# Residual block: gated scan, routed MLP, causal rotary attention, GELU MLP

A Trainium2 kernel in raw Bass, and a series of changes to it. Each change is traced through the code, then its result is given.

The kernel keeps the residual stream `x` in SBUF and passes it through four phases: a gated scan, a routed MLP, 16-head causal attention with rotary embedding, and a GELU MLP. The scan and GELU phases take rows in groups of `WIDE` = 4, with one slot `w` for each row of a group; the attention phase pipelines head pairs, with row `t + 1` started while row `t` finishes. The tensor engine writes the eight PSUM banks, the vector and scalar engines read them, and gpsimd takes elementwise work on SBUF. Most ordering within the phases is by semaphores wrapped in `Signal`: `nth(t, n)` numbers the n-th increment of row or group `t`, and `before(t, n)` equals `nth(t - 1, n)`, the same increment one row or group earlier.

## The inputs

The reference program's inputs, by name, type and shape:

~~~text
L0_attn_x: float32 [16, 256, 128]
L0_attn_Wg: float32 [1, 128]
L0_attn_bg: float32 [1]
L0_attn_Wout: float32 [128, 128]
L0_attn_bout: float32 [128]
L0_ffn_m1: float32 [128, 64]
L0_ffn_m2: float32 [64, 8, 64]
L0_ffn_mb: float32 [8, 64]
L0_ffn_w1: float32 [128, 8, 64]
L0_ffn_w2: float32 [64, 8, 128]
L0_ffn_b2: float32 [128]
L0_c: float32 [16, 128]
L0_wmod: float32 [128, 768]
L1_attn_wq: float32 [1024, 128]
L1_attn_wk: float32 [1024, 128]
L1_attn_wv: float32 [1024, 128]
L1_attn_wo: float32 [128, 1024]
L1_ffn_U1: float32 [128, 32]
L1_ffn_V1: float32 [32, 512]
L1_ffn_b1: float32 [512]
L1_ffn_U2: float32 [512, 32]
L1_ffn_V2: float32 [32, 128]
L1_ffn_b2: float32 [128]
L1_c: float32 [16, 128]
L1_wmod: float32 [128, 768]
~~~

## The kernel

This version passes the check below. Parts that the changes do not touch are left out, as marked.

~~~python
from contextlib import ExitStack
import numpy as np
import concourse.bass as bass
from concourse import mybir
ALU = mybir.AluOpType
ACT = mybir.ActivationFunctionType
AX_X = mybir.AxisListType.X
F32 = mybir.dt.float32
F32R = mybir.dt.float32r
BF16 = mybir.dt.bfloat16
P = 128
B, T, D = 16, 256, 128
NT = T // P
TILES = B * NT
F = 512
FC = F // P
GROUPS, PICK = 8, 64
H, DH = 16, 64
HALF = DH // 2
PAIRS = H // 2
EPS = 1e-5
ROOT_STEPS = 12
ROWS = F + 3 * D
ROWS_SPLIT = 8
SWAP = [(i + 16) % 32 for i in range(32)]
TURN_AT = 2
V_AT = PAIRS - 4
WIDE = 4
class Signal:
    def __init__(self, ctx, nc, name, per_batch):
        self.sem = ctx.enter_context(nc.semaphore(name))
        self.per = per_batch
    def nth(self, t, n):
        return t * self.per + (self.per + n)
    def before(self, t, n):
        return t * self.per + n
def program(nc, a, out):
    ctx = ExitStack()
    with ctx:
        def sb(name, shape, dt=F32):
            return ctx.enter_context(nc.sbuf_tensor(name, shape, dt))
        def sem(name):
            return ctx.enter_context(nc.semaphore(name))
        signals = []
        def sig(name, per):
            signals.append(Signal(ctx, nc, name, per))
            return signals[-1]
        bank = [ctx.enter_context(nc.psum_tensor(f"bank{i}", [P, 512], F32)) for i in range(8)]
# ... lines 49 to 132 left out
        st_v = sem("rstd_vector_step")
        st_s = sem("rstd_root")
        def phase(tag, **counts):
            return {k: sig(f"{tag}_{k}", v) for k, v in counts.items()}
        L1 = phase("scan", xn=WIDE, xT=WIDE, h=WIDE, z=WIDE, g=WIDE, keep=WIDE, gh=WIDE, scanned=WIDE,
                   y=WIDE, gated=WIDE, x=WIDE, stats=WIDE)
        L2 = phase("pick", xn=1, xT=1, h=1, hi=1, lo=1, logits=2, top=2, hits=2, hitsT_ps=1, hitsT=1,
                   first=1, picked=2, hidden=1, hid=2, y=1, gated=1, x=1, stats=1)
        L3 = phase("attn", xn=1, xT=1, h=1, hi=1, lo=1, v_ps=4, v=4, qk_ps=PAIRS, swapped=PAIRS, mul=PAIRS,
                   mul2=PAIRS, rope=PAIRS, s=H, nmax=H, exp=H, inv=H, scaled=H, pT_ps=H, pT=H,
                   oT_ps=PAIRS, oT=PAIRS, y_add=PAIRS, gated=1, x=1, stats=1)
        L3["y"] = L3["y_add"]
        L4 = phase("gelu", xn=WIDE, xT=WIDE, h=WIDE, up=WIDE, act=WIDE * FC, y=WIDE, gated=WIDE, x=WIDE)
        MODS = [(cT, a["cT"]), (wmod, a["wmod"])]
        CONSTS = [
            (ident, a["ident"]), (wg, a["wg"]), (woutT, a["woutT"]), (rows, a["rows"]),
            (m1T, a["m1T"]), (m2, a["m2"]), (u1T, a["u1T"]), (v1, a["v1"]), (u2T, a["u2T"]), (v2, a["v2"]),
            (first, a["first"]), (causal, a["causal"]),
            (w2, a["w2"]), (b1, a["b1"]), (rope_tab, a["rope"]), (woT, a["woT"]),
        ]
        def full(tensor):
            return tensor[tuple(slice(None) for _ in tensor.shape)]
        block = ctx.enter_context(nc.Block())
        @block.sync
        def _(sp):
# ... lines 158 to 171 left out
            with sp.Fori(0, B // WIDE) as t:
                sp.wait_ge(L4["x"].sem, L4["x"].nth(t, WIDE))
                sp.dma_start(out[:, bass.ds(t * (WIDE * NT), WIDE * NT), :],
                             x[:, bass.ds(t * (WIDE * NT), WIDE * NT), :]).then_inc(s_out, 16)
            sp.wait_ge(s_out, 16 * (B // WIDE))
        N_CONST = 16 * (len(CONSTS) + 2)
        def row_tiles(t):
            return x[:, bass.ds(t * NT, NT), :]
        def ahead(t, n):
            return not isinstance(t, int) or t + n < B
        def started(t, n):
            return not isinstance(t, int) or t >= n
        def neighbours(t, p):
            return t + p // PAIRS, p % PAIRS
        @block.vector
        def _(dve):
            dve.memset(ones3[:, :], 1.0).then_inc(pre_v, 1)
            dve.memset(inv[:, :, :], 1.0).then_inc(pre_v, 1)
            dve.wait_ge(pre_s, 1)
            dve.tensor_tensor(silu[:, :, :], cT[:, :, :], silu_e[:, :, :], ALU.mult).then_inc(pre_v, 1)
            dve.wait_ge(s_const, N_CONST)
            for i in range(3):
# ... lines 194 to 209 left out
            def flat(t):
                return t.rearrange("b l k d -> b (l k d)")
# ... lines 212 to 215 left out
            dve.wait_ge(pre_v, 21)
            dve.tensor_tensor(flat(gate_row[:, :, :, :]), flat(gate_a), flat(gate_b), ALU.add).then_inc(pre_v, 1)
            dve.wait_ge(s_x, 32)
            for i in range(TILES):
                dve.bn_stats(stats[:, i, :], x[:, i, :]).then_inc(x_stats, 1)
            dve.wait_ge(x_stats, TILES)
            def finish_rstd(n):
                done = [ROOT_STEPS * n]
                def then(ins, wait=True):
                    ins.then_inc(st_v, 1)
                    done[0] += 1
                    if wait:
                        dve.wait_ge(st_v, done[0])
                then(dve.tensor_tensor(apart[:, :], stats[:, :, 1], stats[:, :, 4], ALU.subtract), False)
                then(dve.tensor_tensor(mean[:, :], stats[:, :, 1], stats[:, :, 4], ALU.add), False)
                then(dve.tensor_tensor(var[:, :], stats[:, :, 2], stats[:, :, 5], ALU.add))
                then(dve.scalar_tensor_tensor(out=apart[:, :], in0=apart[:, :], scalar=0.25, in1=apart[:, :],
                                              op0=ALU.mult, op1=ALU.mult), False)
                then(dve.tensor_scalar(var[:, :], var[:, :], 1.0 / D, EPS, ALU.mult, ALU.add))
                then(dve.tensor_scalar(mean[:, :], mean[:, :], 0.5, None, ALU.mult), False)
                then(dve.tensor_tensor(var[:, :], var[:, :], apart[:, :], ALU.add))
                dve.wait_ge(st_s, n + 1)
                then(dve.reciprocal(rstd[:, :], root[:, :]))
                then(dve.tensor_tensor(newton[:, :], var[:, :], rstd[:, :], ALU.mult))
                then(dve.tensor_tensor(newton[:, :], newton[:, :], rstd[:, :], ALU.mult))
                then(dve.tensor_scalar(newton[:, :], newton[:, :], -0.5, 1.5, ALU.mult, ALU.add))
                then(dve.tensor_tensor(rstd[:, :], rstd[:, :], newton[:, :], ALU.mult))
                assert done[0] == ROOT_STEPS * (n + 1)
            def normalise(S, t, w, row, nth):
                dve.wait_ge(S["xT"].sem, S["xT"].before(t, nth))
                for j in range(NT):
                    i = row * NT + j
                    last = dve.tensor_scalar(
                        xn[:, w, j, :], x[:, bass.ds(i, 1), :].rearrange("p o d -> p (o d)"),
                        mean[:, bass.ds(i, 1)], rstd[:, bass.ds(i, 1)], ALU.subtract, ALU.mult)
                last.then_inc(S["xn"].sem, 1)
            def modulate(S, t, w, row, nth, psum, l, k):
                dve.wait_ge(S["xT"].sem, S["xT"].nth(t, nth))
                dve.tensor_scalar(hT[:, w, :], psum[:, 0:T], modT[:, l, 2 * k + 1, bass.ds(row, 1)],
                                  modT[:, l, 2 * k, bass.ds(row, 1)], ALU.mult, ALU.add).then_inc(S["h"].sem, 1)
            def apply_gate(S, t, w, row, nth, psum, l, k, y=None):
                dve.wait_ge(S["y"].sem, S["y"].nth(t, y or nth))
                gate_bc = gate[:, l, k, bass.ds(row, 1), :].to_broadcast([P, NT, D])
                dve.tensor_tensor(step[:, w, :, :], psum.rearrange("p (j d) -> p j d", j=NT), gate_bc, ALU.mult)\
                   .then_inc(S["gated"].sem, 1)
            def add_step(S, t, w, row, nth):
                dve.wait_ge(S["gated"].sem, S["gated"].nth(t, nth))
                dve.tensor_tensor(row_tiles(row), row_tiles(row), step[:, w, :, :], ALU.add).then_inc(S["x"].sem, 1)
            def new_stats(S, t, row, nth):
                dve.wait_ge(S["x"].sem, S["x"].nth(t, nth))
                for j in range(NT):
                    i = row * NT + j
                    last = dve.bn_stats(stats[:, bass.ds(i, 1), :].rearrange("p o s -> p (o s)"),
                                        x[:, bass.ds(i, 1), :].rearrange("p o d -> p (o d)"))
                last.then_inc(S["stats"].sem, 1)
            def add_gated(S, t, w, row, nth, psum, l, k, with_stats=True, y=None):
                apply_gate(S, t, w, row, nth, psum, l, k, y)
                add_step(S, t, w, row, nth)
                if with_stats:
                    new_stats(S, t, row, nth)
            def scan_ahead(t):
                for w in range(WIDE):
                    normalise(L1, t, w, t * WIDE + w, w + 1)
                for w in range(WIDE):
                    dve.wait_ge(L1["z"].sem, L1["z"].before(t, w + 1))
                    modulate(L1, t, w, t * WIDE + w, w + 1, bank[2 * w + 1], 0, 0)
            def scan_group(t, more):
                for w in range(WIDE):
                    dve.wait_ge(L1["g"].sem, L1["g"].nth(t, w + 1))
                    dve.wait_ge(L1["scanned"].sem, L1["scanned"].before(t, w + 1))
                    dve.tensor_scalar(keep[:, w, :], g[:, w, :], -1.0, 1.0, ALU.mult, ALU.add)\
                       .then_inc(L1["keep"].sem, 1)
                    dve.tensor_tensor(gh[:, w, :], g[:, w, :], hT[:, w, :], ALU.mult).then_inc(L1["gh"].sem, 1)
                    dve.wait_ge(L1["keep"].sem, L1["keep"].nth(t, w + 1))
                    dve.wait_ge(L1["gh"].sem, L1["gh"].nth(t, w + 1))
                    dve.wait_ge(L1["y"].sem, L1["y"].before(t, w + 1))
                    dve.tensor_tensor_scan(scanned[:, w, :], keep[:, w, :], gh[:, w, :], 0.0,
                                           ALU.mult, ALU.add).then_inc(L1["scanned"].sem, 1)
                if more:
                    scan_ahead(t + 1)
                for w in range(WIDE):
                    add_gated(L1, t, w, t * WIDE + w, w + 1, bank[2 * w][:, 0:T], 0, 0)
            finish_rstd(0)
            dve.wait_ge(pre_v, 16)
            scan_ahead(0)
            with dve.Fori(0, B // WIDE - 1) as t:
                scan_group(t, True)
            scan_group(B // WIDE - 1, False)
            dve.wait_ge(L1["stats"].sem, L1["stats"].nth(B // WIDE - 1, WIDE))
            def find_hits(t, j):
                groups = bank[1 + j][:, :].rearrange("p (g k) -> p g k", g=GROUPS)
                dve.wait_ge(L2["logits"].sem, L2["logits"].nth(t, j + 1))
                dve.wait_ge(L2["hitsT_ps"].sem, L2["hitsT_ps"].before(t, 1))
                dve.tensor_reduce(top[:, j, :], groups, AX_X, ALU.max).then_inc(L2["top"].sem, 1)
                dve.wait_ge(L2["top"].sem, L2["top"].nth(t, j + 1))
                dve.tensor_tensor(hits[:, j, :].rearrange("p (g k) -> p g k", g=GROUPS), groups,
                                  top[:, j, :].unsqueeze(2).to_broadcast([P, GROUPS, PICK]),
                                  ALU.is_ge).then_inc(L2["hits"].sem, 1)
            def pick_row(t, par):
# ... lines 315 to 317 left out
                for c2 in range(2):
                    dve.wait_ge(L2["hidden"].sem, L2["hidden"].nth(t, 1))
                    dve.wait_ge(L2["picked"].sem, L2["picked"].nth(t, c2 + 1))
                    if started(t, 2):
                        dve.wait_ge(L2["y"].sem, L2["y"].before(t - 1, 1))
                    dve.scalar_tensor_tensor(
                        out=hid[:, par, 2 * c2:2 * c2 + 2, :].rearrange("p c t -> p (c t)"),
                        in0=bank[6 + c2][:, :], scalar=0.0,
                        in1=picked[:, 2 * c2:2 * c2 + 2, :].rearrange("p c t -> p (c t)"),
                        op0=ALU.max, op1=ALU.mult).then_inc(L2["hid"].sem, 1)
                if ahead(t, 3):
                    normalise(L2, t + 3, 1 - par, t + 3, 1)
# ... lines 330 to 344 left out
            dve.wait_ge(L2["stats"].sem, L2["stats"].nth(B - 1, 1))
            def rotate_ready(t, p):
                dve.wait_ge(L3["qk_ps"].sem, L3["qk_ps"].nth(t, p + 1))
                was = neighbours(t - 1, p + PAIRS - 2)
                dve.wait_ge(L3["rope"].sem, L3["rope"].nth(was[0], was[1] + 1))
            def rotate_swap(t, p):
                dve.stream_shuffle(rope_s[:, p % 2, :], bank[p % 2][:, :], SWAP).then_inc(L3["swapped"].sem, 1)
            def rotate_cos(t, p):
                dve.tensor_tensor(rope_a[:, p % 2, :], bank[p % 2][:, :],
                                  rope_tab[:, 0:2, :].rearrange("p a t -> p (a t)"), ALU.mult)\
                   .then_inc(L3["mul"].sem, 1)
            def row_max(t, h):
                s = bank[2 + h % 2]
                dve.wait_ge(L3["s"].sem, L3["s"].nth(t, h + 1))
                was = t - 1 + (h + H - 4) // H, (h + H - 4) % H
                dve.wait_ge(L3["exp"].sem, L3["exp"].nth(was[0], was[1] + 1))
                dve.tensor_reduce(nmax[:, h % 4, 0:1], s[:, 0:P], AX_X, ALU.max, negate=True)
                dve.tensor_reduce(nmax[:, h % 4, 1:2], s[:, P:3 * P], AX_X, ALU.max, negate=True)\
                   .then_inc(L3["nmax"].sem, 1)
            def divide(t, h, swap=()):
                b = h % 4
                for row, pair in swap:
                    rotate_ready(row, pair)
                dve.wait_ge(L3["exp"].sem, L3["exp"].nth(t, h + 1))
                dve.reciprocal(inv[:, b, :], rsum[:, b, :]).then_inc(L3["inv"].sem, 1)
                for row, pair in swap:
                    rotate_swap(row, pair)
                dve.wait_ge(L3["inv"].sem, L3["inv"].nth(t, h + 1))
                dve.tensor_scalar(probs[:, b, 0:P], probs[:, b, 0:P], inv[:, b, 0:1], None, ALU.mult)
                dve.tensor_scalar(probs[:, b, P:3 * P], probs[:, b, P:3 * P], inv[:, b, 1:2], None, ALU.mult)\
                   .then_inc(L3["scaled"].sem, 1)
            def turn_tiles(t, behind):
                dve.wait_ge(L3["lo"].sem, L3["lo"].before(t, 1))
                dve.wait_ge(L3["xT"].sem, L3["xT"].nth(t, 1))
                if behind:
                    dve.wait_ge(L3["pT"].sem, L3["pT"].nth(t - 1, 2 * TURN_AT + 2))
                for j in range(NT):
                    last = dve.tensor_scalar(hT[:, 0, j * P:(j + 1) * P], bank[4 + j][:, 3 * P:4 * P],
                                             modT[:, 1, 1, bass.ds(t, 1)], modT[:, 1, 0, bass.ds(t, 1)],
                                             ALU.mult, ALU.add)
                last.then_inc(L3["h"].sem, 1)
            def attend_row(t, par, more, start=False):
                def later(n):
                    row, pair = neighbours(t, p + n)
                    return [(row, pair)] if (more if p + n >= PAIRS else not start) else []
                for p in range(PAIRS):
                    for row, pair in later(1):
                        row_max(row, 2 * pair)
                    if not start:
                        for row, pair in later(2):
                            rotate_cos(row, pair)
                    if more and p == TURN_AT - 1:
                        normalise(L3, t + 1, 0, t + 1, 1)
                    for row, pair in later(1):
                        row_max(row, 2 * pair + 1)
                    for row, pair in later(1):
                        divide(row, 2 * pair, later(3))
                        divide(row, 2 * pair + 1)
                    if start and p < PAIRS - 1:
                        for row, pair in later(3):
                            rotate_ready(row, pair)
                            rotate_cos(row, pair)
                            rotate_swap(row, pair)
                    if not start and started(t, 1):
                        if p == 0:
                            apply_gate(L3, t - 1, 0, t - 1, 1, bank[7][:, 0:T], 1, 0, y=PAIRS)
                        if p == 1:
                            add_step(L3, t - 1, 0, t - 1, 1)
                        if p == 3:
                            new_stats(L3, t - 1, t - 1, 1)
                    if more and p == TURN_AT:
                        turn_tiles(t + 1, not start)
# ... lines 417 to 427 left out
            def gelu_ahead(t):
                for w in range(WIDE):
                    normalise(L4, t, w, t * WIDE + w, w + 1)
            def gelu_group(t, more):
                for w in range(WIDE):
                    dve.wait_ge(L4["up"].sem, L4["up"].before(t, w + 1))
                    modulate(L4, t, w, t * WIDE + w, w + 1, bank[4 + w], 1, 1)
                if more:
                    gelu_ahead(t + 1)
                for w in range(WIDE):
                    add_gated(L4, t, w, t * WIDE + w, w + 1, bank[4 + w][:, 0:T], 1, 1, with_stats=False)
            finish_rstd(3)
            gelu_ahead(0)
            with dve.Fori(0, B // WIDE - 1) as t:
                gelu_group(t, True)
            gelu_group(B // WIDE - 1, False)
        @block.scalar
        def _(act):
            for dst, src in CONSTS[len(CONSTS) // 2:]:
                act.dma_start(full(dst), src).then_inc(s_const, 16)
            act.dma_start(bg[:, :], a["bg"].to_broadcast([P, 1])).then_inc(s_const, 16)
            for i in range(2):
                act.dma_start(stage[:, i, :], a["w_attn"][i]).then_inc(s_w[i], 16)
# ... lines 451 to 461 left out
                       .then_inc(pre_s, 1)
            def roots(n):
                act.wait_ge(st_v, ROOT_STEPS * n + 7)
                act.activation(root[:, :], var[:, :], ACT.Sqrt).then_inc(st_s, 1)
            roots(0)
            with act.Fori(0, B // WIDE) as t:
                for w in range(WIDE):
                    act.wait_ge(L1["z"].sem, L1["z"].nth(t, w + 1))
                    act.wait_ge(L1["gh"].sem, L1["gh"].before(t, w + 1))
                    act.activation(g[:, w, :], bank[2 * w + 1][:, 0:T], ACT.Sigmoid, bias=bg[:, 0:1])\
                       .then_inc(L1["g"].sem, 1)
            def modulate_split(t, par):
                act.wait_ge(L2["xT"].sem, L2["xT"].nth(t, 1))
                act.wait_ge(L2["lo"].sem, L2["lo"].before(t, 1))
                act.wait_ge(L2["hidden"].sem, L2["hidden"].before(t - 1, 1))
                shift, scale = modT[:, 0, 2, bass.ds(t, 1)], modT[:, 0, 3, bass.ds(t, 1)]
                act.activation(hT[:, 0, :], bank[0][:, 0:T], ACT.Identity, bias=shift, scale=scale)\
                   .then_inc(L2["h"].sem, 1)
                act.activation(h_hi[:, par, :], bank[0][:, 0:T], ACT.Identity, bias=shift, scale=scale)\
                   .then_inc(L2["hi"].sem, 1)
            def pick_row(t, par):
                act.wait_ge(L2["hitsT_ps"].sem, L2["hitsT_ps"].nth(t, 1))
                act.wait_ge(L2["first"].sem, L2["first"].before(t, 1))
                act.activation(hitsT[:, :, :].rearrange("p c t -> p (c t)"), bank[3][:, :].bitcast(BF16), ACT.Copy)\
                   .then_inc(L2["hitsT"].sem, 1)
                if ahead(t, 2):
                    modulate_split(t + 2, par)
                act.wait_ge(L2["first"].sem, L2["first"].nth(t, 1))
                for c2 in range(2):
                    act.wait_ge(L2["hid"].sem, L2["hid"].before(t, c2 + 1))
                    act.activation(picked[:, 2 * c2:2 * c2 + 2, :].rearrange("p c t -> p (c t)"),
                                   bank[4 + c2][:, :], ACT.Relu).then_inc(L2["picked"].sem, 1)
# ... lines 494 to 504 left out
            def v_out(t, u, par):
                act.wait_ge(L3["v_ps"].sem, L3["v_ps"].nth(t, u + 1))
                act.activation(val[:, par, u // 2, (u % 2) * 512:(u % 2 + 1) * 512], bank[u % 2][:, :], ACT.Copy)\
                   .then_inc(L3["v"].sem, 1)
            def probs_out(t, h):
                act.wait_ge(L3["pT_ps"].sem, L3["pT_ps"].nth(t, h + 1))
                was = neighbours(t - 1, h // 2 + PAIRS - 2)
                act.wait_ge(L3["oT_ps"].sem, L3["oT_ps"].nth(was[0], was[1] + 1))
                act.activation(probsT[:, h % 4, :], bank[4 + h % 2][:, 0:3 * P], ACT.Copy)\
                   .then_inc(L3["pT"].sem, 1)
            def exps(t, h):
                s = bank[2 + h % 2]
                act.wait_ge(L3["nmax"].sem, L3["nmax"].nth(t, h + 1))
                was = t - 1 + (h + H - 4) // H, (h + H - 4) % H
                act.wait_ge(L3["pT_ps"].sem, L3["pT_ps"].nth(was[0], was[1] + 1))
                act.activation(probs[:, h % 4, 0:P], s[:, 0:P], ACT.Exp, bias=nmax[:, h % 4, 0:1],
                               accum_out=rsum[:, h % 4, 0:1])
                act.activation(probs[:, h % 4, P:3 * P], s[:, P:3 * P], ACT.Exp, bias=nmax[:, h % 4, 1:2],
                               accum_out=rsum[:, h % 4, 1:2]).then_inc(L3["exp"].sem, 1)
            def heads_out(t, p):
                act.wait_ge(L3["oT_ps"].sem, L3["oT_ps"].nth(t, p + 1))
                was = neighbours(t - 1, p + PAIRS - 2)
                act.wait_ge(L3["y_add"].sem, L3["y_add"].nth(was[0], was[1] + 1))
                act.activation(oT[:, p % 2, :], bank[6][:, 0:T], ACT.Copy).then_inc(L3["oT"].sem, 1)
            def round_h(t, par):
                act.wait_ge(L3["h"].sem, L3["h"].nth(t, 1))
                act.wait_ge(L3["qk_ps"].sem, L3["qk_ps"].before(t, 1))
                act.activation(h_hi[:, par, :], hT[:, 0, :], ACT.Copy).then_inc(L3["hi"].sem, 1)
            def attend_row(t, par, more, start=False):
                for p in range(PAIRS):
                    if not start:
                        if p >= 1:
                            heads_out(t, p - 1)
                        elif started(t, 1):
                            heads_out(t - 1, PAIRS - 1)
                    for side in range(2):
                        if not start:
                            probs_out(t, 2 * p + side)
                        if not start and p + 1 < PAIRS:
                            exps(t, 2 * p + 2 + side)
                        if more and p == PAIRS - 1:
                            exps(t + 1, side)
                        if more and p == TURN_AT + 1 and side == 0:
                            round_h(t + 1, 1 - par)
                    if more and p >= V_AT:
                        v_out(t + 1, p - V_AT, 1 - par)
# ... lines 551 to 560 left out
            with act.Fori(0, B // WIDE) as t:
                for w in range(WIDE):
                    act.wait_ge(L4["y"].sem, L4["y"].before(t, w + 1))
                    act.wait_ge(L4["up"].sem, L4["up"].nth(t, w + 1))
                    for c in range(FC):
                        act.activation(hid[:, w, c, :], bank[2 * (w % 2) + c // 2][:, (c % 2) * T:(c % 2 + 1) * T],
                                       ACT.Gelu_apprx_tanh, bias=b1[:, c:c + 1]).then_inc(L4["act"].sem, 1)
        @block.gpsimd
        def _(pool):
            pool.wait_ge(s_const, N_CONST)
            pool.tensor_copy(ident_bf[:, :], ident[:, :]).then_inc(w_in_split, 1)
            pool.tensor_copy(first_bf[:, :], first[:, :]).then_inc(w_in_split, 1)
            pool.tensor_copy(causal_bf[:, :], causal[:, :]).then_inc(w_in_split, 1)
            pool.wait_ge(pre_s, 6)
            pool.tensor_copy(w_in_hi[:, :], w_in[:, :]).then_inc(w_in_split, 1)
            pool.wait_ge(w_in_split, 4)
            pool.tensor_tensor(w_in_lo[:, :], w_in[:, :], w_in_hi[:, :].bitcast(F32), ALU.subtract)\
                .then_inc(w_in_split, 1)
            for i in range(3):
                pool.wait_ge(s_w[i % 2], 16 * (i // 2 + 1))
                pool.tensor_copy(w_hi[:, i, :], stage[:, i % 2, :]).then_inc(w_split, 1)
                pool.wait_ge(w_split, 2 * i + 1)
                pool.tensor_tensor(w_lo[:, i, :], stage[:, i % 2, :], w_hi[:, i, :].bitcast(F32),
                                   ALU.subtract).then_inc(w_split, 1)
            with pool.Fori(0, B // 2) as i:
                for par in range(2):
                    t = 2 * i + par
                    pool.wait_ge(L2["hi"].sem, L2["hi"].nth(t, 1))
                    pool.wait_ge(L2["hidden"].sem, L2["hidden"].before(t - 1, 1))
                    pool.tensor_tensor(h_lo[:, par, :], hT[:, 0, :], h_hi[:, par, :].bitcast(F32), ALU.subtract)\
                        .then_inc(L2["lo"].sem, 1)
            def rope(t, p):
                pool.wait_ge(L3["swapped"].sem, L3["swapped"].nth(t, p + 1))
                pool.tensor_tensor(rope_b[:, p % 2, :], rope_s[:, p % 2, :],
                                   rope_tab[:, 2:4, :].rearrange("p a t -> p (a t)"), ALU.mult)\
                    .then_inc(L3["mul2"].sem, 1)
                pool.wait_ge(L3["mul2"].sem, L3["mul2"].nth(t, p + 1))
                pool.wait_ge(L3["mul"].sem, L3["mul"].nth(t, p + 1))
                was = neighbours(t - 1, p + PAIRS - 4)
                pool.wait_ge(L3["s"].sem, L3["s"].nth(was[0], 2 * was[1] + 2))
                pool.tensor_tensor(qk[:, p % 4, :, :].rearrange("p a t -> p (a t)"), rope_a[:, p % 2, :],
                                   rope_b[:, p % 2, :], ALU.add).then_inc(L3["rope"].sem, 1)
            def split_h(t, par):
                pool.wait_ge(L3["h"].sem, L3["h"].nth(t, 1))
                pool.wait_ge(L3["hi"].sem, L3["hi"].nth(t, 1))
                pool.tensor_tensor(h_lo[:, par, :], hT[:, 0, :], h_hi[:, par, :].bitcast(F32), ALU.subtract)\
                    .then_inc(L3["lo"].sem, 1)
            def attend_row(t, par, more, start=False):
                for p in range(PAIRS):
                    if more and p == TURN_AT + 1:
                        split_h(t + 1, 1 - par)
                    if not start and p + 3 < PAIRS:
                        rope(t, p + 3)
                    if more and p + 3 >= PAIRS:
                        rope(t + 1, p + 3 - PAIRS)
# ... lines 616 to 624 left out
        def _(pe):
# ... lines 626 to 654 left out
            def to_d_major(S, t, w, nth, psum):
                pe.wait_ge(S["xn"].sem, S["xn"].nth(t, nth))
                for j in range(NT):
                    last = pe.transpose(psum[:, j * P:(j + 1) * P], xn[:, w, j, :], ident[:, :])
                last.then_inc(S["xT"].sem, 1)
            def bias(psum, k):
                return pe.matmul(psum, ones3[:, :], rows3[:, F + k * D:F + (k + 1) * D], start=False, stop=True)
            def scan_ahead(t):
                for w in range(WIDE):
                    pe.wait_ge(L1["g"].sem, L1["g"].before(t, w + 1))
                    to_d_major(L1, t, w, w + 1, bank[2 * w + 1])
            def scan_group(t, more):
                for w in range(WIDE):
                    pe.wait_ge(L1["h"].sem, L1["h"].nth(t, w + 1))
                    pe.matmul(bank[2 * w + 1][:, 0:T], wg[:, 0:1].to_broadcast([P, P]), hT[:, w, :],
                              start=True, stop=True).then_inc(L1["z"].sem, 1)
                for w in range(WIDE):
                    pe.wait_ge(L1["gated"].sem, L1["gated"].before(t, w + 1))
                    pe.wait_ge(L1["scanned"].sem, L1["scanned"].nth(t, w + 1))
                    for j in range(NT):
                        ps = bank[2 * w][:, j * P:(j + 1) * P]
                        pe.matmul(ps, scanned[:, w, j * P:(j + 1) * P], woutT[:, :], start=True, stop=False)
                        last = bias(ps, 0)
                    last.then_inc(L1["y"].sem, 1)
                if more:
                    scan_ahead(t + 1)
# ... lines 681 to 698 left out
            def find_hidden(t, par):
                pe.wait_ge(L2["hid"].sem, L2["hid"].before(t, 2))
                for c in range(FC):
                    f = slice(F + c * P, F + (c + 1) * P)
                    ps = bank[6 + c // 2][:, (c % 2) * T:(c % 2 + 1) * T]
                    pe.matmul(ps, w_in_hi[:, f], h_hi[:, par, :], start=True, stop=False)
                    pe.matmul(ps, w_in_hi[:, f], h_lo[:, par, :], start=False, stop=False)
                    last = pe.matmul(ps, w_in_lo[:, f], h_hi[:, par, :], start=False, stop=True)
                last.then_inc(L2["hidden"].sem, 1)
            def pick_row(t, par):
                hits_ps = bank[3][:, :].bitcast(BF16)
                pe.wait_ge(L2["hitsT"].sem, L2["hitsT"].before(t, 1))
                for j in range(NT):
                    pe.wait_ge(L2["hits"].sem, L2["hits"].nth(t, j + 1))
# ... lines 713 to 716 left out
                if started(t, 2):
                    pe.wait_ge(L2["gated"].sem, L2["gated"].before(t - 1, 1))
                if ahead(t, 2):
                    to_d_major(L2, t + 2, par, 1, bank[0])
                if ahead(t, 1):
                    find_logits(t + 1, 1 - par)
                pe.wait_ge(L2["hitsT"].sem, L2["hitsT"].nth(t, 1))
                pe.wait_ge(L2["picked"].sem, L2["picked"].before(t, 2))
                for c in range(FC):
                    last = pe.matmul(bank[4 + c // 2][:, (c % 2) * T:(c % 2 + 1) * T], first_bf[:, :],
# ... lines 727 to 732 left out
            def feed_out(t, par, turned):
                turned = turned if ahead(turned, 0) else B - 1
                pe.wait_ge(L2["hi"].sem, L2["hi"].nth(turned, 1))
                pe.wait_ge(L2["hid"].sem, L2["hid"].nth(t, 2))
                for j in range(NT):
                    ps = bank[0][:, j * P:(j + 1) * P]
                    for c in range(FC):
                        pe.matmul(ps, hid[:, par, c, j * P:(j + 1) * P], w2[:, c, :], start=(c == 0), stop=False)
                    last = bias(ps, 1)
                last.then_inc(L2["y"].sem, 1)
# ... lines 743 to 754 left out
            for t in range(B - 4, B):
                pick_row(t, t % 2)
            pe.wait_ge(L2["gated"].sem, L2["gated"].nth(B - 2, 1))
            feed_out(B - 1, 1, B - 1)
            def project_v(t, u, par):
                tok = slice(u // 2 * P, (u // 2 + 1) * P)
                cols = slice((u % 2) * 512, (u % 2 + 1) * 512)
                if u == 0:
                    pe.wait_ge(L3["lo"].sem, L3["lo"].nth(t, 1))
                was = neighbours(t - 1, u + V_AT + 2)
                pe.wait_ge(L3["swapped"].sem, L3["swapped"].nth(was[0], was[1] + 1))
                pe.wait_ge(L3["mul"].sem, L3["mul"].nth(was[0], was[1] + 1))
                ps = bank[u % 2][:, :]
                pe.matmul(ps, h_hi[:, par, tok], w_hi[:, 2, cols], start=True, stop=False)
                pe.matmul(ps, h_hi[:, par, tok], w_lo[:, 2, cols], start=False, stop=False)
                pe.matmul(ps, h_lo[:, par, tok], w_hi[:, 2, cols], start=False, stop=True)\
                  .then_inc(L3["v_ps"].sem, 1)
            def project(t, p, par):
                was = neighbours(t - 1, p + PAIRS - 2)
                pe.wait_ge(L3["swapped"].sem, L3["swapped"].nth(was[0], was[1] + 1))
                pe.wait_ge(L3["mul"].sem, L3["mul"].nth(was[0], was[1] + 1))
                if p < 4:
                    pe.wait_ge(L3["v"].sem, L3["v"].nth(t, p + 1))
                cols = slice(p * P, (p + 1) * P)
                for i in range(2):
                    ps = bank[p % 2][:, i * T:(i + 1) * T]
                    pe.matmul(ps, w_hi[:, i, cols], h_hi[:, par, :], start=True, stop=False)
                    pe.matmul(ps, w_hi[:, i, cols], h_lo[:, par, :], start=False, stop=False)
                    last = pe.matmul(ps, w_lo[:, i, cols], h_hi[:, par, :], start=False, stop=True)
                last.then_inc(L3["qk_ps"].sem, 1)
            def scores(t, h):
                p, side = h // 2, slice((h % 2) * DH, (h % 2 + 1) * DH)
                pe.wait_ge(L3["rope"].sem, L3["rope"].nth(t, p + 1))
                was = t - 1 + (h + H - 2) // H, (h + H - 2) % H
                pe.wait_ge(L3["exp"].sem, L3["exp"].nth(was[0], was[1] + 1))
                s = bank[2 + h % 2]
                q, k = qk[side, p % 4, 0, :], qk[side, p % 4, 1, :]
                pe.matmul(s[:, 0:P], q[:, 0:P], k[:, 0:P], start=True, stop=False)
                pe.matmul(s[:, 0:P], ident_bf[:, :], causal_bf[:, :], start=False, stop=True)
                pe.matmul(s[:, P:3 * P], q[:, P:T], k[:, :], start=True, stop=False)
                pe.matmul(s[:, 2 * P:3 * P], ident_bf[:, :], causal_bf[:, :], start=False, stop=True)\
                  .then_inc(L3["s"].sem, 1)
            def transpose_probs(t, h):
                pe.wait_ge(L3["scaled"].sem, L3["scaled"].nth(t, h + 1))
                was = t - 1 + (h + H - 2) // H, (h + H - 2) % H
                pe.wait_ge(L3["pT"].sem, L3["pT"].nth(was[0], was[1] + 1))
                for blk in range(3):
                    cols = slice(blk * P, (blk + 1) * P)
                    last = pe.transpose(bank[4 + h % 2][:, cols], probs[:, h % 4, cols], ident[:, :])
                last.then_inc(L3["pT_ps"].sem, 1)
            def transpose_tiles(t):
                pe.wait_ge(L3["xn"].sem, L3["xn"].nth(t, 1))
                for j in range(NT):
                    last = pe.transpose(bank[4 + j][:, 3 * P:4 * P], xn[:, 0, j, :], ident[:, :])
                last.then_inc(L3["xT"].sem, 1)
            def weigh(t, p, par):
                if p == 0:
                    pe.wait_ge(L3["v"].sem, L3["v"].nth(t, 4))
                was = neighbours(t - 1, p + PAIRS - 1)
                pe.wait_ge(L3["oT"].sem, L3["oT"].nth(was[0], was[1] + 1))
                pe.wait_ge(L3["pT"].sem, L3["pT"].nth(t, 2 * p + 2))
                for kt in range(NT):
                    for h in (2 * p, 2 * p + 1):
# ... lines 818 to 822 left out
            def project_out(t, p):
                pe.wait_ge(L3["oT"].sem, L3["oT"].nth(t, p + 1))
                if p == 0:
                    pe.wait_ge(L3["gated"].sem, L3["gated"].before(t, 1))
                for j in range(NT):
                    last = pe.matmul(bank[7][:, j * P:(j + 1) * P], oT[:, p % 2, j * P:(j + 1) * P], woT[:, p, :],
                                     start=(p == 0 and j == 0), stop=(p == PAIRS - 1), skip_group_check=True)
                last.then_inc(L3["y_add"].sem, 1)
            def attend_row(t, par, more, start=False):
                for p in range(PAIRS):
                    for side in range(2):
                        if not start and p + 1 < PAIRS:
                            scores(t, 2 * p + 2 + side)
                        if more and p == PAIRS - 1:
                            scores(t + 1, side)
                        if more and p == TURN_AT and side == 0:
                            transpose_tiles(t + 1)
                        if more and p == TURN_AT + 1 and side == 0 and not start:
                            pe.wait_ge(L3["h"].sem, L3["h"].nth(t + 1, 1))
                        if not start:
                            transpose_probs(t, 2 * p + side)
                    if not start and p + 3 < PAIRS:
                        project(t, p + 3, par)
                    if more and p + 3 >= PAIRS:
                        project(t + 1, p + 3 - PAIRS, 1 - par)
                    if more and p >= V_AT:
                        project_v(t + 1, p - V_AT, 1 - par)
                    if not start:
                        if p >= 1:
                            project_out(t, p - 1)
                        elif started(t, 1):
                            project_out(t - 1, PAIRS - 1)
                        weigh(t, p, par)
# ... lines 856 to 865 left out
            def gelu_ahead(t):
                for w in range(WIDE):
                    pe.wait_ge(L4["gated"].sem, L4["gated"].before(t, w + 1))
                    to_d_major(L4, t, w, w + 1, bank[4 + w])
            def up(t, w):
                pe.wait_ge(L4["h"].sem, L4["h"].nth(t, w + 1))
                if w >= 2:
                    pe.wait_ge(L4["act"].sem, L4["act"].nth(t, FC * (w - 1)))
                else:
                    pe.wait_ge(L4["act"].sem, L4["act"].before(t, FC * (w + 3)))
                for c in range(FC):
                    last = pe.matmul(bank[2 * (w % 2) + c // 2][:, (c % 2) * T:(c % 2 + 1) * T],
                                     uv1[:, c * P:(c + 1) * P], hT[:, w, :], start=True, stop=True)
                last.then_inc(L4["up"].sem, 1)
            def down(t, w):
                pe.wait_ge(L4["act"].sem, L4["act"].nth(t, FC * (w + 1)))
                for j in range(NT):
                    ps = bank[4 + w][:, j * P:(j + 1) * P]
                    for c in range(FC):
                        pe.matmul(ps, hid[:, w, c, j * P:(j + 1) * P], uv2[:, c, :], start=(c == 0), stop=False)
                    last = bias(ps, 2)
                last.then_inc(L4["y"].sem, 1)
            pe.wait_ge(L3["gated"].sem, L3["gated"].nth(B - 1, 1))
            with pe.Fori(0, B // WIDE) as t:
                gelu_ahead(t)
# ... lines 891 to 909 left out
def kernel(**inputs):
# ... lines 911 to 915 left out
    def paired(w):
        return w.reshape(H, 2, 2, HALF // 2, D).transpose(0, 2, 1, 3, 4).reshape(H * DH, D)
# ... lines 918 to 941 left out
    args = {k[3:-5]: nc.dram_tensor(k, v.shape, _mybir.dt.from_np(v.dtype), kind="ExternalInput").ap()
            for k, v in arrays.items()}
    out = nc.dram_tensor("out_0_dram", (P, TILES, D), F32, kind="ExternalOutput").ap()
# ... lines 945 to 949 left out
~~~

## The check

Each version is built for the chip and then run in the instruction-level simulator with its race detector on. The run must end, and the outputs must be finite and agree with the reference within bounds. A version can fail by a data race (a PSUM bank conflict among them), a semaphore race, a deadlock, NaN or inf, wrong values, a read of memory that it has not written, or a refusal by the build. The simulator fills memory that was never written with NaN and refuses most reads of bytes that still belong to an earlier tile.

## Change 1, to the kernel above

~~~diff
--- before.py
+++ after.py
@@ -268,16 +268,16 @@
                     last = dve.bn_stats(stats[:, bass.ds(i, 1), :].rearrange("p o s -> p (o s)"),
                                         x[:, bass.ds(i, 1), :].rearrange("p o d -> p (o d)"))
                 last.then_inc(S["stats"].sem, 1)
-            def add_gated(S, t, w, row, nth, psum, l, k, with_stats=True, y=None):
+            def add_gated(S, t, w, row, nth, psum, l, k, y=None):
                 apply_gate(S, t, w, row, nth, psum, l, k, y)
                 add_step(S, t, w, row, nth)
-                if with_stats:
-                    new_stats(S, t, row, nth)
+                new_stats(S, t, row, nth)
             def scan_ahead(t):
                 for w in range(WIDE):
                     normalise(L1, t, w, t * WIDE + w, w + 1)
                 for w in range(WIDE):
                     dve.wait_ge(L1["z"].sem, L1["z"].before(t, w + 1))
+                    dve.wait_ge(L1["gh"].sem, L1["gh"].before(t, w + 1))
                     modulate(L1, t, w, t * WIDE + w, w + 1, bank[2 * w + 1], 0, 0)
             def scan_group(t, more):
                 for w in range(WIDE):
@@ -285,7 +285,6 @@
                     dve.wait_ge(L1["scanned"].sem, L1["scanned"].before(t, w + 1))
                     dve.tensor_scalar(keep[:, w, :], g[:, w, :], -1.0, 1.0, ALU.mult, ALU.add)\
                        .then_inc(L1["keep"].sem, 1)
-                    dve.tensor_tensor(gh[:, w, :], g[:, w, :], hT[:, w, :], ALU.mult).then_inc(L1["gh"].sem, 1)
                     dve.wait_ge(L1["keep"].sem, L1["keep"].nth(t, w + 1))
                     dve.wait_ge(L1["gh"].sem, L1["gh"].nth(t, w + 1))
                     dve.wait_ge(L1["y"].sem, L1["y"].before(t, w + 1))
@@ -294,7 +293,10 @@
                 if more:
                     scan_ahead(t + 1)
                 for w in range(WIDE):
-                    add_gated(L1, t, w, t * WIDE + w, w + 1, bank[2 * w][:, 0:T], 0, 0)
+                    dve.wait_ge(L1["x"].sem, L1["x"].before(t, w + 1))
+                    apply_gate(L1, t, w, t * WIDE + w, w + 1, bank[2 * w][:, 0:T], 0, 0)
+                for w in range(WIDE):
+                    new_stats(L1, t, t * WIDE + w, w + 1)
             finish_rstd(0)
             dve.wait_ge(pre_v, 16)
             scan_ahead(0)
@@ -435,7 +437,9 @@
                 if more:
                     gelu_ahead(t + 1)
                 for w in range(WIDE):
-                    add_gated(L4, t, w, t * WIDE + w, w + 1, bank[4 + w][:, 0:T], 1, 1, with_stats=False)
+                    apply_gate(L4, t, w, t * WIDE + w, w + 1, bank[4 + w][:, 0:T], 1, 1)
+                for w in range(WIDE):
+                    add_step(L4, t, w, t * WIDE + w, w + 1)
             finish_rstd(3)
             gelu_ahead(0)
             with dve.Fori(0, B // WIDE - 1) as t:
@@ -468,6 +472,7 @@
                 for w in range(WIDE):
                     act.wait_ge(L1["z"].sem, L1["z"].nth(t, w + 1))
                     act.wait_ge(L1["gh"].sem, L1["gh"].before(t, w + 1))
+                    act.wait_ge(L1["keep"].sem, L1["keep"].before(t, w + 1))
                     act.activation(g[:, w, :], bank[2 * w + 1][:, 0:T], ACT.Sigmoid, bias=bg[:, 0:1])\
                        .then_inc(L1["g"].sem, 1)
             def modulate_split(t, par):
@@ -582,6 +587,15 @@
                 pool.wait_ge(w_split, 2 * i + 1)
                 pool.tensor_tensor(w_lo[:, i, :], stage[:, i % 2, :], w_hi[:, i, :].bitcast(F32),
                                    ALU.subtract).then_inc(w_split, 1)
+            with pool.Fori(0, B // WIDE) as t:
+                for w in range(WIDE):
+                    pool.wait_ge(L1["g"].sem, L1["g"].nth(t, w + 1))
+                    pool.wait_ge(L1["scanned"].sem, L1["scanned"].before(t, w + 1))
+                    pool.tensor_tensor(gh[:, w, :], g[:, w, :], hT[:, w, :], ALU.mult).then_inc(L1["gh"].sem, 1)
+                for w in range(WIDE):
+                    pool.wait_ge(L1["gated"].sem, L1["gated"].nth(t, w + 1))
+                    row = row_tiles(t * WIDE + w)
+                    pool.tensor_tensor(row, row, step[:, w, :, :], ALU.add).then_inc(L1["x"].sem, 1)
             with pool.Fori(0, B // 2) as i:
                 for par in range(2):
                     t = 2 * i + par
@@ -789,11 +803,11 @@
                 pe.wait_ge(L3["exp"].sem, L3["exp"].nth(was[0], was[1] + 1))
                 s = bank[2 + h % 2]
                 q, k = qk[side, p % 4, 0, :], qk[side, p % 4, 1, :]
-                pe.matmul(s[:, 0:P], q[:, 0:P], k[:, 0:P], start=True, stop=False)
-                pe.matmul(s[:, 0:P], ident_bf[:, :], causal_bf[:, :], start=False, stop=True)
-                pe.matmul(s[:, P:3 * P], q[:, P:T], k[:, :], start=True, stop=False)
-                pe.matmul(s[:, 2 * P:3 * P], ident_bf[:, :], causal_bf[:, :], start=False, stop=True)\
-                  .then_inc(L3["s"].sem, 1)
+                pe.matmul(s[:, 0:P], q[:, 0:P], k[:, 0:P], start=True, stop=False, skip_group_check=True)
+                pe.matmul(s[:, P:3 * P], q[:, P:T], k[:, :], start=True, stop=False, skip_group_check=True)
+                pe.matmul(s[:, 0:4 * P].rearrange("p (b k) -> p b k", b=2)[:, :, 0:P], ident_bf[:, :],
+                          causal_bf[:, :].unsqueeze(1).to_broadcast([P, 2, P]), start=False, stop=True,
+                          skip_group_check=True).then_inc(L3["s"].sem, 1)
             def transpose_probs(t, h):
                 pe.wait_ge(L3["scaled"].sem, L3["scaled"].nth(t, h + 1))
                 was = t - 1 + (h + H - 2) // H, (h + H - 2) % H
~~~

The change moves the scan phase's `gh` product and residual add to the gpsimd engine, splits the gelu phase's gating and adding into two loops, and has `scores` add both causal masks with one strided matmul. Two things are to be checked: whether every access to `hT`, `g`, `step` and `x` stays ordered across engines, and whether the mask matmul adds to the scores in `s[:, 0:P]`.

The gpsimd `gh` product waits for `L1["g"].nth(t, w + 1)`; behind that `g` stand `z` and `h`, so `hT[:, w, :]` is written. The vector engine waits for `gh.nth(t, w + 1)` for all four `w` before `scan_ahead(t + 1)` rewrites `hT`. ACT rewrites `g` after `gh.before` and `keep.before`, its two readers. `step` is rewritten after `x.before`; the gpsimd add waits on `gated`, and `new_stats` on `x`. In the gelu phase each `add_step` waits on `gated`. These accesses are ordered.

In `scores` the first matmul writes columns 0–127 with `start=True`. The second, into `s[:, P:3 * P]` of the same bank, also has `start=True`. The Trainium skill's page "PSUM — Partial Sum Buffer" states that such a matmul clears the `has_written` bits, not the data, of the whole bank on the quadrants it writes. Both write 128 partitions, so the bits of columns 0–127 are clear again.

The mask matmul names columns 0–127 and 256–383 with `start=False`. It adds on 256–383. On 0–127 it overwrites, so the first 128 queries of every head lose their scores and keep only the mask.

Verdict: it gives wrong values.

Result: the version gave wrong values.

~~~text
output 0 (16, 256, 128): relative error 8.221e-02 (under 2e-2 is asked for); farthest at (13, 2, 95): -2.5559630393981934 for -1.1955304145812988
~~~

## Change 2, to the kernel above

~~~diff
--- before.py
+++ after.py
@@ -139,7 +139,7 @@
         L2 = phase("pick", xn=1, xT=1, h=1, hi=1, lo=1, logits=2, top=2, hits=2, hitsT_ps=1, hitsT=1,
                    first=1, picked=2, hidden=1, hid=2, y=1, gated=1, x=1, stats=1)
         L3 = phase("attn", xn=1, xT=1, h=1, hi=1, lo=1, v_ps=4, v=4, qk_ps=PAIRS, swapped=PAIRS, mul=PAIRS,
-                   mul2=PAIRS, rope=PAIRS, s=H, nmax=H, exp=H, inv=H, scaled=H, pT_ps=H, pT=H,
+                   mul2=PAIRS, rope=PAIRS, s=H, nmax=H, exp=H, inv=PAIRS, scaled=H, pT_ps=H, pT=H,
                    oT_ps=PAIRS, oT=PAIRS, y_add=PAIRS, gated=1, x=1, stats=1)
         L3["y"] = L3["y_add"]
         L4 = phase("gelu", xn=WIDE, xT=WIDE, h=WIDE, up=WIDE, act=WIDE * FC, y=WIDE, gated=WIDE, x=WIDE)
@@ -361,18 +361,20 @@
                 dve.tensor_reduce(nmax[:, h % 4, 0:1], s[:, 0:P], AX_X, ALU.max, negate=True)
                 dve.tensor_reduce(nmax[:, h % 4, 1:2], s[:, P:3 * P], AX_X, ALU.max, negate=True)\
                    .then_inc(L3["nmax"].sem, 1)
-            def divide(t, h, swap=()):
-                b = h % 4
-                for row, pair in swap:
-                    rotate_ready(row, pair)
-                dve.wait_ge(L3["exp"].sem, L3["exp"].nth(t, h + 1))
-                dve.reciprocal(inv[:, b, :], rsum[:, b, :]).then_inc(L3["inv"].sem, 1)
-                for row, pair in swap:
-                    rotate_swap(row, pair)
-                dve.wait_ge(L3["inv"].sem, L3["inv"].nth(t, h + 1))
-                dve.tensor_scalar(probs[:, b, 0:P], probs[:, b, 0:P], inv[:, b, 0:1], None, ALU.mult)
-                dve.tensor_scalar(probs[:, b, P:3 * P], probs[:, b, P:3 * P], inv[:, b, 1:2], None, ALU.mult)\
-                   .then_inc(L3["scaled"].sem, 1)
+            def divide(t, p, swap):
+                pair = slice(2 * p % 4, 2 * p % 4 + 2)
+                for row, other in swap:
+                    rotate_ready(row, other)
+                dve.wait_ge(L3["exp"].sem, L3["exp"].nth(t, 2 * p + 2))
+                dve.reciprocal(inv[:, pair, :], rsum[:, pair, :]).then_inc(L3["inv"].sem, 1)
+                for row, other in swap:
+                    rotate_swap(row, other)
+                dve.wait_ge(L3["inv"].sem, L3["inv"].nth(t, p + 1))
+                for h in (2 * p, 2 * p + 1):
+                    b = h % 4
+                    dve.tensor_scalar(probs[:, b, 0:P], probs[:, b, 0:P], inv[:, b, 0:1], None, ALU.mult)
+                    dve.tensor_scalar(probs[:, b, P:3 * P], probs[:, b, P:3 * P], inv[:, b, 1:2], None, ALU.mult)\
+                       .then_inc(L3["scaled"].sem, 1)
             def turn_tiles(t, behind):
                 dve.wait_ge(L3["lo"].sem, L3["lo"].before(t, 1))
                 dve.wait_ge(L3["xT"].sem, L3["xT"].nth(t, 1))
@@ -398,8 +400,7 @@
                     for row, pair in later(1):
                         row_max(row, 2 * pair + 1)
                     for row, pair in later(1):
-                        divide(row, 2 * pair, later(3))
-                        divide(row, 2 * pair + 1)
+                        divide(row, pair, later(3))
                     if start and p < PAIRS - 1:
                         for row, pair in later(3):
                             rotate_ready(row, pair)
@@ -762,7 +763,6 @@
                 if u == 0:
                     pe.wait_ge(L3["lo"].sem, L3["lo"].nth(t, 1))
                 was = neighbours(t - 1, u + V_AT + 2)
-                pe.wait_ge(L3["swapped"].sem, L3["swapped"].nth(was[0], was[1] + 1))
                 pe.wait_ge(L3["mul"].sem, L3["mul"].nth(was[0], was[1] + 1))
                 ps = bank[u % 2][:, :]
                 pe.matmul(ps, h_hi[:, par, tok], w_hi[:, 2, cols], start=True, stop=False)
~~~

The change makes `divide` handle a pair of heads with one reciprocal and one `inv` increment, and drops the wait on `swapped` from `project_v`. Two things are to be checked: whether the paired waits on `exp` and `inv` cover both heads' `rsum` and `inv` slots, and whether each `project_v` write to `bank[u % 2]` follows the `rotate_swap` read of that bank, in the `start` pass too.

`divide(t, p, swap)` waits for `exp.nth(t, 2 * p + 2)`, the later head's `exps`, and ACT runs the heads in order, so both `rsum` slots of `pair` are written. One reciprocal fills both `inv` slots with one increment; eight pairs match `inv=PAIRS`, and the wait for `nth(t, p + 1)` precedes all four scalings. The pairing holds.

`project_v` writes `bank[u % 2]` and now waits for that bank's vector reads only through `mul`. In later rows `rotate_swap` of a pair runs in iteration pair - 3 and `rotate_cos` in pair - 2, so `mul` comes second. The `start` branch calls `rotate_cos(row, pair)` before `rotate_swap(row, pair)` for pairs 0 and 1 of the first row.

For row 0, `u` = 2 gives `was` = (0, 0), so the tensor engine waits for `mul` at 8 + 1 = 9. The cosine product of pair 0 supplies it, and `stream_shuffle` then still reads `bank[0]`. The waits of `project(0, 0)` and `project(0, 1)` name pairs 6 and 7 of the row before, so nothing orders the matmul into `bank[0]` after that read. `u` = 3 repeats this on `bank[1]`, later in the queue. The two engines collide in `bank[0]`.

Verdict: it fails with a data race.

Result: the version failed with a data race.

~~~text
PsumBankConflict: PSUM bank conflict (core 0): PE WRITE(bank0) and the earlier DVE READ(bank0) both use PSUM bank 0, partitions 0-31, and nothing orders them: the earlier instruction is DVE instruction #448 and engine PE is only synchronized with DVE instructions through #447. Two engines may not access one 2048-byte PSUM bank within the same 32-partition quadrant at the same time, reads included and whether or not their bytes overlap (here partitions 0-127 on DVE and 0-127 on PE): the bank is one single-ported RAM per partition and the hardware does not arbitrate. On trn2 the NEFF runs to completion and NRT reports TRAINIUM_NC_ERROR_TYPE_PSUM_COLLISION (NRT_EXEC_COMPLETED_WITH_ERR, code 1004), a colliding read can return corrupted data and a colliding Activation or DVE write is mostly dropped; measured for every pairing of a PE write, an Activation read or write and a DVE read or write in one block, clean across quadrants and across banks. Order the two with a semaphore wait, or put them on different banks. (neuron-cc's scheduler fences such pairs, in a pass concourse does not run; Tile serializes the accesses to each PSUM bank.)
[cut]
~~~

## Change 3, to the kernel above

~~~diff
--- before.py
+++ after.py
@@ -789,11 +789,11 @@
                 pe.wait_ge(L3["exp"].sem, L3["exp"].nth(was[0], was[1] + 1))
                 s = bank[2 + h % 2]
                 q, k = qk[side, p % 4, 0, :], qk[side, p % 4, 1, :]
-                pe.matmul(s[:, 0:P], q[:, 0:P], k[:, 0:P], start=True, stop=False)
-                pe.matmul(s[:, 0:P], ident_bf[:, :], causal_bf[:, :], start=False, stop=True)
-                pe.matmul(s[:, P:3 * P], q[:, P:T], k[:, :], start=True, stop=False)
-                pe.matmul(s[:, 2 * P:3 * P], ident_bf[:, :], causal_bf[:, :], start=False, stop=True)\
-                  .then_inc(L3["s"].sem, 1)
+                pe.matmul(s[:, 0:P], q[:, 0:P], k[:, 0:P], start=True, stop=False, skip_group_check=True)
+                pe.matmul(s[:, P:3 * P], q[:, P:T], k[:, :], start=False, stop=False, skip_group_check=True)
+                pe.matmul(s[:, 0:4 * P].rearrange("p (b k) -> p b k", b=2)[:, :, 0:P], ident_bf[:, :],
+                          causal_bf[:, :].unsqueeze(1).to_broadcast([P, 2, P]), start=False, stop=True,
+                          skip_group_check=True).then_inc(L3["s"].sem, 1)
             def transpose_probs(t, h):
                 pe.wait_ge(L3["scaled"].sem, L3["scaled"].nth(t, h + 1))
                 was = t - 1 + (h + H - 2) // H, (h + H - 2) % H
~~~

The change has `scores` issue its second score matmul with `start=False` and add both causal masks with one strided matmul over the bank. Two things are to be checked: whether the matmul into `s[:, P:3 * P]` overwrites what the bank held before, and whether the strided mask matmul lands on exactly `s[:, 0:P]` and `s[:, 2 * P:3 * P]` and adds to the scores there.

The first matmul writes `s[:, 0:P]` with `start=True`. `q[:, 0:P]` has 128 columns, so the output spans 128 partitions, all four quadrants. A start matmul clears the `has_written` bits of its whole 2 KiB bank on the quadrants it writes, then sets those of its own columns, 0–127. The second matmul writes columns 128–383 of the same partitions with `start=False`. Every bit there is clear, so it overwrites the old contents and sets the bits. The `exp` wait for head `h - 2` stands in front, so ACT has finished with the old scores.

`s[:, 0:4 * P]` is the bank's 512 columns. Split with `b=2` it gives two runs of 256, and `[:, :, 0:P]` keeps columns 0–127 and 256–383, which are `s[:, 0:P]` and `s[:, 2 * P:3 * P]`. The moving operand is `causal_bf` twice, 256 columns, one copy for each block.

Matmuls complete in program order and no start flag comes between, so both blocks have their bits set and the mask is added. Columns 128–255 stay unmasked. The `s` increment sits on this last matmul, so `row_max` reads finished scores.

Verdict: it passes the check.

Result: the version passed the check.

## Change 4, to the kernel above

~~~diff
--- before.py
+++ after.py
@@ -830,6 +830,8 @@
                 last.then_inc(L3["y_add"].sem, 1)
             def attend_row(t, par, more, start=False):
                 for p in range(PAIRS):
+                    if more and p == TURN_AT + 1 and not start:
+                        pe.wait_ge(L3["h"].sem, L3["h"].nth(t + 1, 1))
                     for side in range(2):
                         if not start and p + 1 < PAIRS:
                             scores(t, 2 * p + 2 + side)
@@ -837,8 +839,6 @@
                             scores(t + 1, side)
                         if more and p == TURN_AT and side == 0:
                             transpose_tiles(t + 1)
-                        if more and p == TURN_AT + 1 and side == 0 and not start:
-                            pe.wait_ge(L3["h"].sem, L3["h"].nth(t + 1, 1))
                         if not start:
                             transpose_probs(t, 2 * p + side)
                     if not start and p + 3 < PAIRS:
~~~

The change moves the tensor engine's wait on `L3["h"]` in `attend_row` to the top of the iteration, ahead of the first `scores` call. Two things are to be checked: whether everything `turn_tiles` and the vector work before it need is issued without that `scores` call, and whether `transpose_probs` still writes `bank[4]` and `bank[5]` only after `turn_tiles` has read them.

At `p == TURN_AT + 1`, that is 3, the delayed call is `scores(t, 8)`. `turn_tiles(t + 1, ...)` ends vector iteration 2. It waits for `lo` of row `t`, for `xT` from `transpose_tiles(t + 1)` in tensor iteration 2, and for `pT.nth(t, 6)`, which is `probs_out` of head 5, fed by `transpose_probs(t, 5)` in tensor iteration 2.

The vector work in front of it in iteration 2 is `row_max` and `divide` of heads 6 and 7, `rotate_cos` of pair 4 and `rotate_swap` of pair 5. Heads 6 and 7 are scored in tensor iteration 2, and `project` of pairs 4 and 5 runs in iterations 1 and 2. Head 8 is first read by `row_max` in vector iteration 3. So `h` arrives without `scores(t, 8)`, and no circle forms.

`turn_tiles` reads `bank[4 + j][:, 3 * P:4 * P]` and increments `h` on its second read. In iteration 3 `transpose_probs` of heads 6 and 7 writes `bank[4]` and `bank[5]`. Both calls stand after the moved wait on the same queue. Between the wait's new and old place lies only `scores(t, 8)`, which writes `bank[2]`.

Verdict: it passes the check.

Result: the version passed the check.

## Change 5, to the kernel above

~~~diff
--- before.py
+++ after.py
@@ -139,7 +139,7 @@
         L2 = phase("pick", xn=1, xT=1, h=1, hi=1, lo=1, logits=2, top=2, hits=2, hitsT_ps=1, hitsT=1,
                    first=1, picked=2, hidden=1, hid=2, y=1, gated=1, x=1, stats=1)
         L3 = phase("attn", xn=1, xT=1, h=1, hi=1, lo=1, v_ps=4, v=4, qk_ps=PAIRS, swapped=PAIRS, mul=PAIRS,
-                   mul2=PAIRS, rope=PAIRS, s=H, nmax=H, exp=H, inv=H, scaled=H, pT_ps=H, pT=H,
+                   mul2=PAIRS, rope=PAIRS, s=H, nmax=H, exp=H, inv=PAIRS, scaled=H, pT_ps=H, pT=H,
                    oT_ps=PAIRS, oT=PAIRS, y_add=PAIRS, gated=1, x=1, stats=1)
         L3["y"] = L3["y_add"]
         L4 = phase("gelu", xn=WIDE, xT=WIDE, h=WIDE, up=WIDE, act=WIDE * FC, y=WIDE, gated=WIDE, x=WIDE)
~~~

The change declares the attention phase's `inv` signal with `PAIRS` counts per row in place of `H`, and leaves `divide` as it is. Two things are to be checked: whether the wait on `L3["inv"]` in `divide` holds in every row until that head's reciprocal has completed, and whether the per-row count used by `nth` equals the increments `divide` makes on `inv` in a row.

`nth(t, n)` is `t * per + (per + n)`. With `per` = 8, row 0 numbers its first increment 9, so the count stands at 8 before it. Head `h` of row 0 waits for 9 + h and its reciprocal brings the count to 9 + h: these waits hold, and row 0 ends at 24. Head 0 of row 1 waits for 8 + 8 + 1 = 17. That value was reached by head 8 of row 0, so the wait passes before the new reciprocal has completed. The `tensor_scalar` on `probs[:, b, 0:P]` then reads `inv[:, b, 0:1]`, slot 0, with nothing ordering it after the write.

`divide` is called for `2 * pair` and `2 * pair + 1` of eight pairs and increments `inv` each time: 16 a row against a declared 8. The wait falls eight further behind with every row.

Being on one engine is no cover. The Trainium skill's page "VectorE: DVE Perf Modes" states that the drain between vector operations does not make a same-engine read-after-write safe. For odd heads the scaling directly follows its reciprocal. The read of `inv` races in row 1.

Verdict: it fails with a data race.

Result: the version failed with a data race.

~~~text
RaceCondition: Single-core race (core 0)
READ(inv) without proper synchronization with prior op WRITE(inv) which is DVE instruction #555, but this READ is only synchronized with DVE instructions through #551.
Prior Instruction I-1384 : DVE Reciprocal wait:S[attn_exp]>=33 out=[dt.float32@inv_set:[[8, 128], [1, 2]]] in=[dt.float32@rsum_set:[[8, 128], [1, 2]]]  update:S[attn_inv]++1
Current Instruction I-1387 : DVE TensorScalarPtr wait:S[attn_inv]>=17 out=[dt.float32@hid_set:[[4096, 128], [1, 128]]] in=[dt.float32@hid_set:[[4096, 128], [1, 128]], dt.float32@inv_set:[[8, 128], [1, 1]]] op0=AluOpType.mult reverse0=False op1=AluOpType.bypass reverse1=False apply_transpose=False is_tensor_scalar_addr=False is_scalar_tensor_tensor=False is_tensor_tensor_scan=False negate_second_output=False 
~~~

## Change 6, to the kernel above

~~~diff
--- before.py
+++ after.py
@@ -139,7 +139,7 @@
         L2 = phase("pick", xn=1, xT=1, h=1, hi=1, lo=1, logits=2, top=2, hits=2, hitsT_ps=1, hitsT=1,
                    first=1, picked=2, hidden=1, hid=2, y=1, gated=1, x=1, stats=1)
         L3 = phase("attn", xn=1, xT=1, h=1, hi=1, lo=1, v_ps=4, v=4, qk_ps=PAIRS, swapped=PAIRS, mul=PAIRS,
-                   mul2=PAIRS, rope=PAIRS, s=H, nmax=H, exp=H, inv=H, scaled=H, pT_ps=H, pT=H,
+                   mul2=PAIRS, rope=PAIRS, s=H, nmax=H, exp=H, inv=PAIRS, scaled=H, pT_ps=H, pT=H,
                    oT_ps=PAIRS, oT=PAIRS, y_add=PAIRS, gated=1, x=1, stats=1)
         L3["y"] = L3["y_add"]
         L4 = phase("gelu", xn=WIDE, xT=WIDE, h=WIDE, up=WIDE, act=WIDE * FC, y=WIDE, gated=WIDE, x=WIDE)
@@ -361,18 +361,20 @@
                 dve.tensor_reduce(nmax[:, h % 4, 0:1], s[:, 0:P], AX_X, ALU.max, negate=True)
                 dve.tensor_reduce(nmax[:, h % 4, 1:2], s[:, P:3 * P], AX_X, ALU.max, negate=True)\
                    .then_inc(L3["nmax"].sem, 1)
-            def divide(t, h, swap=()):
-                b = h % 4
-                for row, pair in swap:
-                    rotate_ready(row, pair)
-                dve.wait_ge(L3["exp"].sem, L3["exp"].nth(t, h + 1))
-                dve.reciprocal(inv[:, b, :], rsum[:, b, :]).then_inc(L3["inv"].sem, 1)
-                for row, pair in swap:
-                    rotate_swap(row, pair)
-                dve.wait_ge(L3["inv"].sem, L3["inv"].nth(t, h + 1))
-                dve.tensor_scalar(probs[:, b, 0:P], probs[:, b, 0:P], inv[:, b, 0:1], None, ALU.mult)
-                dve.tensor_scalar(probs[:, b, P:3 * P], probs[:, b, P:3 * P], inv[:, b, 1:2], None, ALU.mult)\
-                   .then_inc(L3["scaled"].sem, 1)
+            def divide(t, p, swap):
+                pair = slice(2 * p % 4, 2 * p % 4 + 2)
+                for row, other in swap:
+                    rotate_ready(row, other)
+                dve.wait_ge(L3["exp"].sem, L3["exp"].nth(t, 2 * p + 2))
+                dve.reciprocal(inv[:, pair, :], rsum[:, pair, :]).then_inc(L3["inv"].sem, 1)
+                for row, other in swap:
+                    rotate_swap(row, other)
+                dve.wait_ge(L3["inv"].sem, L3["inv"].nth(t, p + 1))
+                for h in (2 * p, 2 * p + 1):
+                    b = h % 4
+                    dve.tensor_scalar(probs[:, b, 0:P], probs[:, b, 0:P], inv[:, b, 0:1], None, ALU.mult)
+                    dve.tensor_scalar(probs[:, b, P:3 * P], probs[:, b, P:3 * P], inv[:, b, 1:2], None, ALU.mult)\
+                       .then_inc(L3["scaled"].sem, 1)
             def turn_tiles(t, behind):
                 dve.wait_ge(L3["lo"].sem, L3["lo"].before(t, 1))
                 dve.wait_ge(L3["xT"].sem, L3["xT"].nth(t, 1))
@@ -398,8 +400,7 @@
                     for row, pair in later(1):
                         row_max(row, 2 * pair + 1)
                     for row, pair in later(1):
-                        divide(row, 2 * pair, later(3))
-                        divide(row, 2 * pair + 1)
+                        divide(row, pair, later(3))
                     if start and p < PAIRS - 1:
                         for row, pair in later(3):
                             rotate_ready(row, pair)
@@ -771,7 +772,6 @@
                   .then_inc(L3["v_ps"].sem, 1)
             def project(t, p, par):
                 was = neighbours(t - 1, p + PAIRS - 2)
-                pe.wait_ge(L3["swapped"].sem, L3["swapped"].nth(was[0], was[1] + 1))
                 pe.wait_ge(L3["mul"].sem, L3["mul"].nth(was[0], was[1] + 1))
                 if p < 4:
                     pe.wait_ge(L3["v"].sem, L3["v"].nth(t, p + 1))
~~~

The change makes `divide` handle a pair of heads with one reciprocal and one `inv` increment, and drops the wait on `swapped` from `project`. Two things are to be checked: whether each `project` write to `bank[p % 2]` follows the `rotate_swap` read of that bank, in the `start` pass too, and whether the paired waits on `exp` and `inv` cover both heads' `rsum` and `inv` slots.

`project(t, p)` writes `bank[p % 2]` and waits on `mul` for the pair two places earlier. From pair 2 of row 0 onwards, `rotate_swap` of a pair is issued in vector iteration pair - 3, inside `divide`, and `rotate_cos` in iteration pair - 2. The vector queue is a strict FIFO, so the `mul` increment stands behind the swap's read.

The `start` branch reverses the two for pairs 0 and 1 of row 0. Their banks are next projected into by `project(0, 2)` and `project(0, 3)`. On the tensor queue `project_v(0, 2)` precedes the former and still waits for `swapped` at 8 + 1 = 9, pair 0. `project_v(0, 3)` precedes the latter and waits for 10, pair 1. `project(0, 0)` and `project(0, 1)` name a row before the first, which has no swap. Every write follows its read.

`divide` waits for `exp.nth(t, 2 * p + 2)`, the second head, and ACT runs the heads in order, so both `rsum` slots are filled. One reciprocal writes both `inv` slots, with eight increments a row for `inv=PAIRS`. The wait for `nth(t, p + 1)` precedes all four scalings.

Verdict: it passes the check.

Result: the version passed the check.
